# A change to a kernel

A Trainium2 kernel in raw Bass. Each change is traced through the code before it is run; then its result is given, and at the end why.

## The inputs

From the reference program:

~~~python
kernel_name = 'mk_adj_preln_d2_adj_128_8f1b4a'
~~~

The reference program's inputs, by name, type and shape:

~~~text
x: float32 [16, 1024, 128]
adj: float32 [1024, 1024]
L0_gnn_weight: float32 [128, 128]
L0_gnn_bias: float32 [128]
L1_gnn_w3_w: float32 [128, 256]
L1_gnn_w3_b: float32 [128]
L1_gnn_u3_w: float32 [128, 128]
L1_gnn_u3_b: float32 [128]
L1_gnn_w4_w: float32 [128, 256]
L1_gnn_w4_b: float32 [128]
L1_gnn_w5_w: float32 [128, 256]
L1_gnn_w5_b: float32 [128]
L1_gnn_u5_w: float32 [128, 128]
L1_gnn_u5_b: float32 [128]
~~~

## The kernel

This version passes the check below. Parts that the changes do not touch are left out, as marked.

~~~python
import concourse.bass as bass
from concourse import mybir
from contextlib import ExitStack
def gnn_kernel(nc, x, adj, w0, b0, w3, b3, u3, c3, w4, b4, w5, b5, u5, c5, out):
    F32 = mybir.dt.float32
    F16 = mybir.dt.float16
    I32 = mybir.dt.int32
    ACT = mybir.ActivationFunctionType
    ALU = mybir.AluOpType
    BATCHES, NODES, D = x.shape
    P = 128
    BLOCKS = NODES // P
    HALF = NODES // 2
    HB = BLOCKS // 2
# ... lines 15 to 18 left out
    EPS = 1e-5
    K_A0, K_S1, K_S2, K_A1, K_S3, K_B1, K_S4 = range(7)
# ... lines 21 to 27 stand in the diff
    SIDES = (slice(0, 4, 3), slice(1, 3))
    SCALE16 = 1024.0
# ... lines 30 to 41 left out
    with ctx:
# ... lines 43 to 50 left out
        t_hi = sb("t_hi", [P, KS, HB, HALF], F16)
        t_lo = sb("t_lo", [P, KS, HB, HALF], F16)
# ... lines 53 to 58 left out
        ones = sb("ones", [P, P])
        block_max = sb("block_max", [P, BLOCKS])
        tops = sb("tops", [P, 2])
        top_diag = sb("top_diag", [P, 2, P])
        top = sb("top", [P, 2])
# ... lines 64 to 84 left out
        t2_rows = s16[:, :, :, :].rearrange("p s q n -> p (s q n)").bitcast(F32).rearrange(
            "p (b q k) -> p b q k", b=HB, k=HB)
        nx_hi = sb("nx_hi", [P, 8, HB, D], F16)
        nx_lo = sb("nx_lo", [P, 8, HB, D], F16)
        ny_hi = sb("ny_hi", [P, 8, HB, D], F16)
# ... lines 90 to 98 stand in the diff
        m_hi = sb("m_hi", [P, 4, HALF], F16)
        m_lo = sb("m_lo", [P, 4, HALF], F16)
        rh = sb("rh", [P, 4, HALF])
        m_sum = rh
# ... lines 103 to 108 stand in the diff
        rstd = two("rstd", [P, 2 * BLOCKS])
        var_eps = two("var_eps", [P, 2 * BLOCKS])
        newton = two("newton", [P, 2 * BLOCKS])
        shift = two("shift", [P, 2 * BLOCKS])
        ps_a, ps_b, ps_c = bank("ps_a"), bank("ps_b"), bank("ps_c")
# ... lines 114 to 117 left out
        L_BANK = {0: ps_v[0], 3: ps_v[1], 2: ps_u[0], 1: ps_u[1]}
        END_BANK = {0: ps_u[0], 3: ps_u[1], 2: ps_u[2], 1: ps_a}
# ... lines 120 to 125 stand in the diff
        b0_in = sem("b0_in")
        adj_in_done = [sem(f"adj_in_done{k}") for k in range(BLOCKS)]
# ... lines 128 to 130 left out
        top_ready = sem("top_ready")
# ... lines 132 to 135 left out
        wT_done = sem("wT_done")
        w_hi_done = sem("w_hi_done")
        w_lo_done = sem("w_lo_done")
        bias_done = sem("bias_done")
        adjT_done = sem("adjT_done")
        t_sum_done = sem("t_sum_done")
        t_hi_done = sem("t_hi_done")
        t_lo_done = sem("t_lo_done")
# ... lines 144 to 151 left out
        prod_done = sem("prod_done")
# ... lines 153 to 155 left out
        l0_done = sem("l0_done")
        end_done = sem("end_done")
        evac_done = sem("evac_done")
        m_hi_done = sem("m_hi_done")
# ... lines 160 to 166 left out
        n_hi_done = [sem(f"n_hi_done{layer}") for layer in range(2)]
        c_done = sem("c_done")
        m_lo_done = sem("m_lo_done")
# ... lines 170 to 177 left out
        x1_ready = sem("x1_ready")
# ... lines 179 to 181 left out
        n_sum_done = [sem(f"n_sum_done{layer}") for layer in range(2)]
        n_lo_done = [sem(f"n_lo_done{layer}") for layer in range(2)]
# ... lines 184 to 187 left out
        def quarter(t, q):
            return t[:, HB * q:HB * (q + 1), :]
        def flat(t):
            return t.rearrange("p b d -> p (b d)")
        def rows(t, b0_, k0):
# ... lines 193 to 200 stand in the diff
            layer(0, 0)
            layer(0, 1)
# ... lines 203 to 227 left out
            return ROUNDS * p + 2 + 2 * t + slot + (slot + 1 if t == END and not final(p) else 0)
        def g_layer(p, slot):
# ... lines 230 to 235 stand in the diff
        def sums_made(s):
            p, t, slot = step_of(s)
# ... lines 238 to 240 left out
        def moments(e, p, layer, slot):
# ... lines 242 to 244 left out
            def wait_apart(done):
                e.wait_ge(op, c + done)
                e.sem_inc(moment_asked, 1)
# ... lines 248 to 271 left out
                e.tensor_tensor(r[:, :], r[:, :], t[:, :], op=ALU.mult).then_inc(op, 1)
            e.wait_ge(op, c + MOMENT_OPS - 1)
# ... lines 274 to 282 stand in the diff
                if p > 1:
# ... lines 284 to 293 stand in the diff
        block = ctx.enter_context(nc.Block())
        @block.sync
        def _(sp):
            def batches(p, slot):
                return slice(4 * p + 2 * slot, 4 * p + 2 * slot + 2)
# ... lines 299 to 305 stand in the diff
                             x_dram[:, batches(p, slot), :]).then_inc(x_loaded[n % 4], 16)
            def store(p, slot):
                n = n_layer(p, slot)
                sp.wait_ge(out_ready, 2 * n + 2)
                sp.dma_start(out_dram[:, batches(p, slot), :],
                             xr[n % 4].rearrange("p (n b) d -> p n (b d)", n=2)
                             ).then_inc(stored[n % 4], 16)
            def turn(p, t, slot, g):
                s, e = n_step(p, t, slot), n_sum(p, t, slot)
                if t == 0 and slot == 0:
                    for k in range(2):
                        sp.wait_ge(first_in[1][k], 4 * 16 * (p + 1))
# ... lines 318 to 395 left out
        def _(pool):
# ... lines 397 to 401 left out
            def scale_weights():
# ... lines 403 to 422 left out
                for w, by, also in ((WZR, GATES, m_inv[:, :]), (WR, GATES, m_inv[:, :]), (WV, CAND, m_inv[:, :]),
                                    (UZR, GATES, 1.0 / SCALE16), (UV, CAND, 1.0 / SCALE16)):
                    last = nc.gpsimd.tensor_scalar(w_raw[:, w, :], w_raw[:, w, :], w_scale[:, by:by + 1], also,
# ... lines 426 to 437 left out
        def _(pe):
            pe.wait_ge(ident_done, 2)
            def transpose_rows(k, js=range(HB)):
                for j in js:
                    unit = HB * T_RANK[k] + j
# ... lines 443 to 449 stand in the diff
                    for i in range(HB):
                        last = nc.tensor.transpose(ps_adj[unit % len(ps_adj)][:, i * P:(i + 1) * P],
                                                   T_ROWS[k][:, j, :, i], ident[:, :])
# ... lines 453 to 458 stand in the diff
                last.then_inc(wT_done, 1)
            def block_product(k, a_hi, a_lo, js=range(HB)):
                opens, o = k in OPENS, P_BANK[k]
                for j in js:
                    for n, (a, b) in enumerate(((a_hi, t_hi), (a_hi, t_lo), (a_lo, t_hi))):
                        last = nc.tensor.matmul(o[:, :], a[:, PLACE[k], j, :], b[:, k, j, :],
                                                start=(opens and j == 0 and n == 0), stop=(j == HB - 1 and n == 2),
                                                skip_group_check=not opens)
# ... lines 467 to 473 stand in the diff
                elif k == K_S2:
                    pe.wait_ge(evac_done, 3 * g + 1)
                elif k == K_S3:
                    pe.wait_ge(evac_done, 3 * g + 2)
                elif k == K_B1:
# ... lines 479 to 484 stand in the diff
                n = n_layer(p, slot)
                if js[0] == 0:
                    bank_free(g_layer(p, slot), k)
                    pe.wait_ge(n_hi_done[0], split_count(n, k))
                    pe.wait_ge(n_lo_done[0], split_count(n, k))
                block_product(k, ny_hi, ny_lo, js)
            def rest_of_layer(p, slot):
                layer_product(p, slot, K_S1)
                layer_product(p, slot, K_S2)
                layer_product(p, slot, K_A1, range(HB // 2))
                layer_product(p, slot, K_S3)
                layer_product(p, slot, K_A1, range(HB // 2, HB))
                layer_product(p, slot, K_B1)
# ... lines 498 to 503 stand in the diff
                    pe.wait_ge(n_lo_done[1], split_count(n, k))
# ... lines 505 to 518 left out
            def r_product(g, q):
                pe.wait_ge(m_hi_done, 4 * g + POS[q] + 1)
                pe.wait_ge(m_lo_done, 4 * g + POS[q] + 1)
                product(U_BANK[q], WR, m_hi, m_lo, q, start=False).then_inc(r_done, 1)
            def z_product(s, q):
                pe.wait_ge(r_ready, 4 * s + POS[q] + 1)
                product(U_BANK[q], WZR, m_hi, m_lo, q, start=False, reopen=True).then_inc(z_done, 1)
            def v_product(s, q):
                if 4 * s + POS[q] >= 2:
                    pe.wait_ge(cand_ready, 4 * s + POS[q] - 1)
                product(V_BANK[q], WV, m_hi, m_lo, q, stop=False)
                pe.wait_ge(rh_hi_done, 4 * s + POS[q] + 1)
                pe.wait_ge(rh_lo_done, 4 * s + POS[q] + 1)
# ... lines 532 to 539 stand in the diff
                    nc.tensor.matmul(out_block, m_hi[:, q, c], w_hi[:, L0, :], start=True, stop=False)
# ... lines 541 to 584 stand in the diff
                    v_product(s, 2)
                    v_product(s, 1)
                    rest_of_layer(p, slot)
            def step(p, t, slot):
                g, s, before = g_step(p, t, slot), n_step(p, t, slot), layer_before(p, t, slot)
                step_product(p, t, slot, K_A0)
# ... lines 591 to 593 left out
                else:
# ... lines 595 to 600 stand in the diff
                step_product(p, t, slot, K_S2)
                step_product(p, t, slot, K_A1)
                step_product(p, t, slot, K_S3)
# ... lines 604 to 608 left out
                if before is not None:
                    pe.wait_ge(x1_ready, 4 * n_layer(*before) + 4)
# ... lines 611 to 634 left out
            for q in QUARTERS:
                pe.wait_ge(h_ready, 2 * s + 1 + POS[q] // 2)
                for k in range(HB):
                    last = nc.tensor.transpose(END_BANK[q][:, k * P:(k + 1) * P], h[1][:, q, k * P:(k + 1) * P],
                                               ident[:, :])
                last.then_inc(end_done, 1)
        @block.scalar
        def _(act):
            act.dma_start(w_raw[:, L0, :], w0).then_inc(w0_in, 16)
            nc.scalar.preload_act_table(ACT.Sigmoid)
            act.wait_ge(adj_in_done[HB - 1], 16)
            for n, w in enumerate((w3, w4, w5)):
                act.dma_start(w_in[:, 2 * n:2 * n + 2, :], w.rearrange("o (a c) -> o a c", a=2)
                              ).then_inc(weights_in, 16)
            for k, w in ((UZR, u3), (UV, u5)):
                act.dma_start(w_raw[:, k, :], w).then_inc(weights_in, 16)
# ... lines 651 to 661 stand in the diff
                act.wait_ge(w0_in, 16)
                nc.scalar.activation(w_hi[:, L0, :], w_raw[:, L0, :], ACT.Identity, scale=top_scale[:, 1:2]
                                     ).then_inc(w_hi_done, 1)
            def round_turned_weights():
                act.wait_ge(wT_done, 1)
                nc.scalar.activation(w_hi[:, 1:5, :].rearrange("p k d -> p (k d)"), ps_u[0][:, :], ACT.Copy)
                nc.scalar.activation(w_hi[:, 5, :], ps_u[1][:, 0:D], ACT.Copy).then_inc(w_hi_done, 1)
            def ysc_free(p, layer, slot):
                if layer == 0 and slot == 0 and p > 0:
                    act.wait_ge(n_lo_done[1], 4 * n_layer(p - 1, 1) + 4)
                elif layer == 0 and slot == 1:
                    act.wait_ge(n_lo_done[0], 4 * n_layer(p, 0) + 4)
# ... lines 674 to 677 left out
            def normalise(p, layer, slot, quarters=range(4)):
                n = n_layer(p, slot)
                act.wait_ge(moment_op[layer], MOMENT_OPS * (n + 1))
                if quarters[0] == 0:
                    ysc_free(p, layer, slot)
                source = xr[n % 4]
                for q in quarters:
                    for b in range(HB * q, HB * (q + 1)):
                        last = nc.scalar.activation(ysc[:, b, :], source[:, b, :], ACT.Relu,
                                                    bias=shift[slot][:, b:b + 1], scale=rstd[slot][:, b:b + 1])
                    last.then_inc(y_ready[layer], 1)
            def round_n(p, layer, slot, part):
                n, dest = n_layer(p, slot), (ny_hi, nx_hi)[layer]
                rows4 = ysc[:, :, :].rearrange("p (q b) d -> p q (b d)", q=4)
                dest8 = dest[:, :, :, :].rearrange("p k b d -> p k (b d)")
                if part < 2:
                    act.wait_ge(y_ready[layer], 4 * n + 2 * part + 2)
                else:
                    act.wait_ge(n_sum_done[layer], 4 * n + part + 1)
# ... lines 697 to 703 stand in the diff
                                     ).then_inc(h16_hi_done, 1)
            def round_s(p, t, slot, part):
                e = n_sum(p, t, slot)
                act.wait_ge(s_done, 4 * e + 2 * part + 2)
                for k in ((K_S1, K_S2), (K_S3, K_S4))[part]:
                    if e > 0:
                        act.wait_ge(turned_hi[k], 16 * e)
                nc.scalar.activation(s16_hi[:, 2 * part:2 * part + 2, :], state_sum[:, 2 * part:2 * part + 2, :],
                                     ACT.Copy).then_inc(s16_hi_done, 1)
            def evacuate(g, s, n, order=STEP_ORDER):
                k, q = ((K_A0, 0), (K_S2, 1), (K_S3, 3))[n]
# ... lines 715 to 725 stand in the diff
                    act.wait_ge(c_done, 3 * g + {0: 1, 3: 2, 1: 3}[q])
                    source = m_sum[:, q, :]
                nc.scalar.activation(m_hi[:, q, :], source, ACT.Copy, scale=M_SCALE).then_inc(m_hi_done, 1)
            def candidate(s, q):
                act.wait_ge(v_done, 4 * s + POS[q] + 1)
                nc.scalar.activation(cand[:, q, :], V_BANK[q][:, :], ACT.Tanh,
                                     bias=bias[:, BV:BV + 1], scale=w_inv[:, CAND:CAND + 1]).then_inc(cand_ready, 1)
            def sigmoid_r(s, q):
                act.wait_ge(r_done, 4 * s + POS[q] + 1)
# ... lines 735 to 743 left out
            def round_rh(s, q):
                act.wait_ge(rh_done, 4 * s + POS[q] + 1)
                nc.scalar.activation(rh_hi[:, q, :], rh[:, q, :], ACT.Copy).then_inc(rh_hi_done, 1)
            def layer(p, slot):
                g = g_layer(p, slot)
                if p == 0 and slot == 0:
                    normalise(0, 0, 0)
# ... lines 751 to 791 stand in the diff
                    s = n_step(p - 1, t, other)
# ... lines 793 to 795 left out
                    evacuate(g, s + 1, 0, LAYER_ORDER)
# ... lines 797 to 816 left out
            def step(p, t, slot):
# ... lines 818 to 902 left out
                if steps_ahead(p, t, slot, 3, 1):
                    round_n(p + 1, 0, 0, 3)
                if steps_ahead(p, t, slot, END, 1):
                    round_n(p + 1, 1, 0, 3)
# ... lines 907 to 912 stand in the diff
                candidate(s, q)
        @block.vector
        def _(dve):
            def block_top(b):
                dve.wait_ge(adj_in_done[b], 16)
                last = nc.vector.tensor_reduce(block_max[:, b:b + 1], adj_in[:, b, :], axis=mybir.AxisListType.X,
                                               op=ALU.max, apply_absolute_value=True)
                if b == BLOCKS - 1:
                    last.then_inc(top_op, 1)
            def top_factors():
# ... lines 923 to 929 left out
                dve.wait_ge(ident_done, 2)
# ... lines 931 to 939 stand in the diff
                                        ALU.mult, ALU.max).then_inc(top_op, 1)
# ... lines 941 to 947 left out
                nc.vector.tensor_scalar(l0_inv[:, :], top_inv[:, 0:1], 2.0 ** -M_EXP, top_inv[:, 1:2],
                                        ALU.mult, ALU.mult).then_inc(top_ready, 1)
            def sum_rows(k):
                if k == K_S1:
                    dve.wait_ge(adjT_done, HB)
                    nc.vector.tensor_sub(A11, A21, A11).then_inc(t_sum_done, 1)
                elif k == K_S2:
# ... lines 955 to 970 stand in the diff
                        ).then_inc(t_lo_done, 1)
            def sum_weights():
                dve.wait_ge(weights_in, 5 * 16)
                nc.vector.tensor_add(w_raw[:, WZR:WV + 1, :], w_in[:, 0:6:2, :], w_in[:, 1:6:2, :]
                                     ).then_inc(w_sum, 1)
                dve.wait_ge(w_sum, 1)
                nc.vector.tensor_sub(w_raw[:, WZR, :], w_raw[:, WZR, :], w_raw[:, WR, :]).then_inc(w_sum, 1)
                dve.wait_ge(w_sum, 2)
                nc.vector.tensor_reduce(w_max[:, :], w_raw[:, WZR:UV + 1, :], axis=mybir.AxisListType.X, op=ALU.max,
                                        apply_absolute_value=True).then_inc(w_maxed, 1)
# ... lines 981 to 985 left out
            def rest_weights():
                dve.wait_ge(w_hi_done, 1)
                nc.vector.scalar_tensor_tensor(out=w_lo[:, L0, :], in0=w_raw[:, L0, :], scalar=top_scale[:, 1:2],
                                               in1=w_hi[:, L0, :], op0=ALU.mult, op1=ALU.subtract
                                               ).then_inc(w_lo_done, 1)
# ... lines 991 to 995 left out
            def statistics0(p, slot):
                n = n_layer(p, slot)
                source = xr[n % 4]
                dve.wait_ge(x_loaded[n % 4], 16 * (n // 4 + 1))
                for b in range(2 * BLOCKS):
                    last = nc.vector.bn_stats(stats[slot][:, b, :], source[:, b, :])
                last.then_inc(stats_done[0], 1)
            def bias_x(p, slot):
                n = n_layer(p, slot)
                dve.wait_ge(b0_in, 16)
                dve.wait_ge(y_ready[0], 4 * n + 4)
                nc.vector.tensor_add(xr[n % 4], xr[n % 4], b0_rows[:, :].unsqueeze(1).to_broadcast([P, 2 * BLOCKS, D])
                                     ).then_inc(x_biased, 1)
            def layer_sum(p, slot):
                n = n_layer(p, slot)
                x1 = xr[n % 4]
                dve.wait_ge(x_biased, n + 1)
                def quarter_stats(q):
                    dve.wait_ge(x1_ready, 4 * n + POS[q] + 1)
                    for b in range(HB * q, HB * (q + 1)):
                        last = nc.vector.bn_stats(stats[slot][:, b, :], x1[:, b, :])
                    if POS[q] == 3:
                        last.then_inc(stats_done[1], 1)
                for k, q in enumerate(QUARTERS):
                    dve.wait_ge(l0_done, 4 * n + POS[q] + 1)
                    nc.vector.scalar_tensor_tensor(out=flat(quarter(x1, q)), in0=L_BANK[q][:, :], scalar=l0_inv[:, :],
                                                   in1=flat(quarter(x1, q)), op0=ALU.mult, op1=ALU.add
                                                   ).then_inc(x1_ready, 1)
                    if k > 0:
                        quarter_stats(QUARTERS[k - 1])
                quarter_stats(QUARTERS[3])
            def rest_n(p, layer, slot, part):
                n, hi, lo = n_layer(p, slot), (ny_hi, nx_hi)[layer], (ny_lo, nx_lo)[layer]
# ... lines 1029 to 1040 stand in the diff
                if 0 in parts:
                    dve.wait_ge(n_lo_done[layer], 4 * n + 2)
                    if layer == 0:
                        dve.wait_ge(y_ready[0], 4 * n + 4)
                    nc.vector.tensor_add(b1, b0_, b1).then_inc(done, 1)
                    nc.vector.tensor_sub(b0_, a0, b0_).then_inc(done, 1)
                if 1 in parts:
                    dve.wait_ge(done, 4 * n + 1)
                    nc.vector.tensor_sub(a0, b1, a0).then_inc(done, 1)
                    dve.wait_ge(done, 4 * n + 3)
                    nc.vector.tensor_sub(a1, a1, a0).then_inc(done, 1)
            def first_h(p, slot):
                for k in range(2):
                    part = (slice(None), slice(2 * k, 2 * k + 2), slice(None))
                    dve.wait_ge(first_in[slot][k], 4 * 16 * (p + 1))
                    nc.vector.tensor_add(h[slot][part], h16_hi[slot][part], h16_lo[slot][part]
                                         ).then_inc(h_first_done, 1)
            def sum_m(g, q, order=STEP_ORDER):
                k, bank_in, evac = {0: (K_A1, ps_b, 1), 3: (K_S3, ps_c, 3), 1: (K_S4, ps_c, 2)}[q]
                dve.wait_ge(evac_done, 3 * g + evac)
# ... lines 1061 to 1068 stand in the diff
                part = (slice(None), SIDES[side], slice(None))
                dve.wait_ge(cand_ready, 4 * s + 2 * side + 2)
                nc.vector.scalar_tensor_tensor(out=cand[part], in0=cand[part], scalar=SCALE16, in1=h[slot][part],
# ... lines 1072 to 1074 left out
                nc.vector.tensor_mul(cand[part], cand[part], z[part]).then_inc(zdiff_done, 1)
                dve.wait_ge(zdiff_done, 2 * s + side + 1)
                nc.vector.tensor_add(h[slot][part], h[slot][part], cand[part]).then_inc(h_ready, 1)
            def rest_h16(s, slot, side):
                part = (slice(None), SIDES[side], slice(None))
# ... lines 1080 to 1108 left out
            def output(p, slot, high, batch):
                n = n_layer(p, slot)
                x1 = xr[n % 4][:, BLOCKS * batch:BLOCKS * (batch + 1), :].rearrange("p b d -> p (b d)")
                part = (n16_hi if high else n16_lo)[slot][:, 2 * batch:2 * batch + 2, :, :].rearrange("p q b d -> p (q b d)")
                dve.wait_ge((end_hi_in if high else end_lo_in)[batch], 2 * 16 * (n + 1))
                if high:
                    dve.wait_ge(out_lo_ready, 2 * n + batch + 1)
                nc.vector.scalar_tensor_tensor(out=x1, in0=part, scalar=1.0 / SCALE16, in1=x1, op0=ALU.mult,
                                               op1=ALU.add).then_inc(out_ready if high else out_lo_ready, 1)
            def layer(p, slot):
                g = g_layer(p, slot)
                if p == 0 and slot == 0:
                    statistics0(0, 0)
                    for b in range(BLOCKS):
                        block_top(b)
# ... lines 1124 to 1172 stand in the diff
                    s, e = n_step(p - 1, t, other), n_sum(p - 1, t, other)
                    if slot == 1:
                        rest_n(p, 0, 1, 2)
# ... lines 1176 to 1198 left out
            def step(p, t, slot):
# ... lines 1200 to 1293 left out
                if p > 0 and t == 1 and slot == 0:
                    for high in (False, True):
                        for batch in range(2):
                            output(p - 1, 1, high, batch)
                if first0 and p == 0:
# ... lines 1299 to 1304 stand in the diff
            new_state(s, 1, 1)
            for q in QUARTERS:
                dve.wait_ge(end_done, POS[q] + 1)
# ... lines 1308 to 1328 left out
~~~

## The check

Each version is built for the chip and then run in the instruction-level simulator with its race detector on. The run must end, and the outputs must be finite and agree with the reference within bounds. A version can fail by a data race, a semaphore race, a deadlock, NaN or inf, wrong values, a read of memory that it has not written, or a refusal by the build. The simulator fills memory that was never written with NaN and refuses most reads of bytes that still belong to an earlier tile.

## Change 1, to the kernel above

~~~diff
--- before.py
+++ after.py
@@ -21,7 +21,9 @@
     KS = 7
     STEP_ORDER = (K_A0, K_S1, K_S2, K_A1, K_S3, K_B1, K_S4)
     LAYER_ORDER = (K_A0, K_S1, K_S2, K_S3, K_A1, K_B1, K_S4)
-    START_ORDER = (K_A0, K_A1, K_S1, K_S2, K_S3, K_B1, K_S4)
+    K_Y12 = KS
+    DIRECT = ((0, K_A0, K_A1), (2, K_A0, K_A1), (3, K_Y12, K_S4), (1, K_Y12, K_S4))
+    DIRECT_RANK = {0: 0, 2: 1, 3: 2, 1: 3}
     PLACE = {K_A0: 0, K_A1: 1, K_B1: 3, K_S2: 4, K_S4: 5, K_S3: 6, K_S1: 7}
     QUARTERS = (0, 3, 2, 1)
     POS = {0: 0, 3: 1, 2: 2, 1: 3}
@@ -90,9 +92,6 @@
         ny_lo = sb("ny_lo", [P, 8, HB, D], F16)
         n16_hi = [ny_hi[:, 4 * k:4 * k + 4, :, :] for k in range(2)]
         n16_lo = [ny_lo[:, 4 * k:4 * k + 4, :, :] for k in range(2)]
-        w_room = nx_hi[:, :, :, :].rearrange("p k b d -> p (k b d)").bitcast(F32)
-        w_raw = w_room[:, 0:6 * D].rearrange("p (k d) -> p k d", d=D)
-        w_in = w_room[:, 6 * D:12 * D].rearrange("p (k d) -> p k d", d=D)
         xr = [sb(f"xr{k}", [P, 2 * BLOCKS, D])[:, :, :] for k in range(3)]
         xr.append(area[:, 3, :, :].rearrange("p q n -> p (q n)").rearrange("p (b d) -> p b d", d=D))
         ysc = sb("ysc", [P, 2 * BLOCKS, D])
@@ -103,6 +102,8 @@
         cand = rh
         rh_hi = sb("rh_hi", [P, 4, HALF], F16)
         rh_lo = sb("rh_lo", [P, 4, HALF], F16)
+        w_raw, w_in = (half[:, :, :].rearrange("p q n -> p (q n)").bitcast(F32)[:, 0:6 * D].rearrange(
+            "p (k d) -> p k d", d=D) for half in (rh_hi, rh_lo))
         stats = two("stats", [P, 2 * BLOCKS, 6])
         mean = two("mean", [P, 2 * BLOCKS])
         gap = two("gap", [P, 2 * BLOCKS])
@@ -120,6 +121,8 @@
         ps_adj = ps_u + ps_v
         P_BANK = {K_A0: ps_a, K_S1: ps_c, K_S2: ps_a, K_A1: ps_b, K_S3: ps_a, K_B1: ps_a, K_S4: ps_c}
         OPENS = (K_A0, K_S1, K_A1)
+        def direct_bank(g, q):
+            return (ps_a, ps_b, ps_c)[(DIRECT_RANK[q] + g) % 3]
         w0_in = sem("w0_in")
         weights_in = sem("weights_in")
         biases_in = sem("biases_in")
@@ -193,8 +196,10 @@
             return t[:, b0_:b0_ + HB, :].rearrange("p b (q k) -> p b q k", k=BLOCKS)[:, :, :, k0:k0 + HB]
         A11, A12 = rows(adj_in, 0, 0), rows(adj_in, 0, HB)
         A21, A22 = rows(adj_in, HB, 0), rows(adj_in, HB, HB)
-        T_ROWS = {K_A0: A11, K_A1: A12, K_S4: A22, K_S1: A11, K_S2: t2_rows, K_S3: A21, K_B1: A12}
-        T_ORDER = (K_A0, K_A1, K_S4, K_S1, K_S2, K_S3, K_B1)
+        T_ROWS = {K_A0: A11, K_A1: A12, K_Y12: A21, K_S4: A22, K_S1: A11, K_S2: t2_rows, K_S3: A21, K_B1: A12}
+        T_ORDER = (K_A0, K_A1, K_Y12, K_S4, K_S1, K_S2, K_S3, K_B1)
+        T_PLACE = {k: k for k in range(KS)}
+        T_PLACE[K_Y12] = K_B1
         T_RANK = {k: n for n, k in enumerate(T_ORDER)}
         T_SUMMED = {K_S1: 1, K_S2: 2, K_S3: 3, K_B1: 4}
         def all_rounds(layer, step):
@@ -230,6 +235,8 @@
             return slot if p == 0 else ROUNDS * (p - 1) + 10 + 2 * slot
         def made(g, k, order=STEP_ORDER):
             return KS * g + order.index(k) + 1
+        def made_direct(g, q):
+            return KS * (g + 1) if DIRECT_RANK[q] == 3 else KS * g + DIRECT_RANK[q] + 1
         def step_of(s):
             p, rest = divmod(s, 2 * STEPS)
             return p, rest // 2, rest % 2
@@ -274,9 +281,7 @@
             e.tensor_tensor(shift[slot][:, :], mean[slot][:, :], r[:, :], op=ALU.mult).then_inc(op, 1)
         def n_place_free(e, p, layer, slot, part):
             ks = ((K_A0, K_A1), (K_B1,), (K_S1, K_S2), (K_S3, K_S4))[part]
-            if layer == 0 and slot == 1 and p == 0:
-                e.wait_ge(prod_done, max(made(0, k, START_ORDER) for k in ks))
-            elif layer == 0 and slot == 1:
+            if layer == 0 and slot == 1 and p > 0:
                 e.wait_ge(prod_done, max(made(g_layer(p, 0), k, LAYER_ORDER) for k in ks))
             elif layer == 0 and p > 0:
                 e.wait_ge(prod_done, KS * (g_layer(p - 1, 1) + 1))
@@ -284,10 +289,7 @@
                     e.wait_ge(out_ready, 4 * (p - 1))
             elif layer == 1 and slot == 0 and p > 0:
                 e.wait_ge(prod_done, max(made(g_step(p - 1, END, 1), k) for k in ks))
-            elif layer == 1 and slot == 0:
-                e.wait_ge(wT_done, 1)
-                e.wait_ge(w_lo_done, 1)
-            elif layer == 1:
+            elif layer == 1 and slot == 1:
                 e.wait_ge(prod_done, max(made(g_step(p, 0, 0), k) for k in ks))
                 if part < 2:
                     e.wait_ge(first_in[0][part], 4 * 16 * (p + 1))
@@ -299,7 +301,7 @@
             def load_x(p, slot):
                 n = n_layer(p, slot)
                 if n == 3:
-                    sp.wait_ge(t_lo_done, KS * HB)
+                    sp.wait_ge(t_lo_done, (KS + 1) * HB)
                 if n >= 4:
                     sp.wait_ge(stored[n % 4], 16 * (n // 4))
                 sp.dma_start(xr[n % 4].rearrange("p (n b) d -> p n (b d)", n=2),
@@ -443,7 +445,7 @@
                     if k in T_SUMMED:
                         pe.wait_ge(t_sum_done, T_SUMMED[k])
                     else:
-                        pe.wait_ge(adj_in_done[j + (HB if k == K_S4 else 0)], 16)
+                        pe.wait_ge(adj_in_done[j + (HB if k in (K_Y12, K_S4) else 0)], 16)
                     if unit >= len(ps_adj):
                         pe.wait_ge(t_hi_done, unit - len(ps_adj) + 1)
                         pe.wait_ge(t_lo_done, unit - len(ps_adj) + 1)
@@ -453,6 +455,7 @@
                     last.then_inc(adjT_done, 1)
             def transpose_weights():
                 pe.wait_ge(w_scaled, 1)
+                pe.wait_ge(t_lo_done, (KS + 1) * HB)
                 for k in range(1, 6):
                     last = nc.tensor.transpose(ps_u[k // 5][:, (k - 1) % 4 * D:((k - 1) % 4 + 1) * D],
                                                w_raw[:, k, :], ident[:, :])
@@ -467,7 +470,9 @@
                 if js[-1] == HB - 1:
                     last.then_inc(prod_done, 1)
             def bank_free(g, k):
-                if k == K_A0 and g > 0:
+                if k == K_A0 and g == 2:
+                    pe.wait_ge(m_lo_done, 4 * g)
+                elif k == K_A0 and g > 0:
                     pe.wait_ge(m_lo_done, 4 * (g - 1) + 1 + POS[2])
                 elif k == K_S1 and g > 0:
                     pe.wait_ge(c_done, 3 * g)
@@ -479,6 +484,24 @@
                     pe.wait_ge(evac_done, 3 * g + 3)
                 elif k == K_S4:
                     pe.wait_ge(c_done, 3 * g + 2)
+            def direct_product(g, q):
+                o = direct_bank(g, q)
+                if g == 0 and DIRECT_RANK[q] == 3:
+                    pe.wait_ge(m_lo_done, 1)
+                elif g == 1:
+                    pe.wait_ge(m_lo_done, DIRECT_RANK[q] + 2)
+                batch = q // 2
+                for half, k in enumerate(DIRECT[DIRECT_RANK[q]][1:]):
+                    pe.wait_ge(t_hi_done, HB * (T_RANK[k] + 1))
+                    pe.wait_ge(t_lo_done, HB * (T_RANK[k] + 1))
+                    pe.wait_ge(n_hi_done[0], 4 * g + 2 * batch + 2)
+                    pe.wait_ge(n_lo_done[0], 4 * g + 2 * batch + 2)
+                    for j in range(HB):
+                        for n, (a, b) in enumerate(((ny_hi, t_hi), (ny_hi, t_lo), (ny_lo, t_hi))):
+                            last = nc.tensor.matmul(o[:, :], a[:, 4 * g + q - q % 2 + half, j, :],
+                                                    b[:, T_PLACE[k], j, :], start=(half == 0 and j == 0 and n == 0),
+                                                    stop=(half == 1 and j == HB - 1 and n == 2))
+                last.then_inc(prod_done, KS - 3 if DIRECT_RANK[q] == 3 else 1)
             def split_count(n, k):
                 return 4 * n + {K_A0: 1, K_A1: 1, K_B1: 2, K_S1: 3, K_S2: 3, K_S3: 4, K_S4: 4}[k]
             def layer_product(p, slot, k, js=range(HB)):
@@ -498,6 +521,9 @@
                 layer_product(p, slot, K_S4)
             def step_product(p, t, slot, k):
                 bank_free(g_step(p, t, slot), k)
+                if p == 0 and t == 0 and slot == 0:
+                    pe.wait_ge(t_hi_done, HB * (T_RANK[k] + 1))
+                    pe.wait_ge(t_lo_done, HB * (T_RANK[k] + 1))
                 if t == 0:
                     n = n_layer(p, slot)
                     pe.wait_ge(n_hi_done[1], split_count(n, k))
@@ -532,8 +558,8 @@
                 product(V_BANK[q], UV, rh_hi, rh_lo, q, start=False).then_inc(v_done, 1)
             def layer_out(p, slot, q):
                 g, n = g_layer(p, slot), n_layer(p, slot)
-                pe.wait_ge(m_hi_done, 4 * g + POS[q] + 1)
-                pe.wait_ge(m_lo_done, 4 * g + POS[q] + 1)
+                pe.wait_ge(m_hi_done, 4 * g + (4 if p == 0 else POS[q] + 1))
+                pe.wait_ge(m_lo_done, 4 * g + (4 if p == 0 else POS[q] + 1))
                 for k in range(HB):
                     c = slice(k * P, (k + 1) * P)
                     out_block = L_BANK[q][:, k * D:(k + 1) * D]
@@ -541,44 +567,39 @@
                     nc.tensor.matmul(out_block, m_hi[:, q, c], w_lo[:, L0, :], start=False, stop=False)
                     last = nc.tensor.matmul(out_block, m_lo[:, q, c], w_hi[:, L0, :], start=False, stop=True)
                 last.then_inc(l0_done, 1)
-            def transposed(k):
-                pe.wait_ge(t_hi_done, HB * (T_RANK[k] + 1))
-                pe.wait_ge(t_lo_done, HB * (T_RANK[k] + 1))
             def layer(p, slot):
                 if p == 0 and slot == 0:
                     transpose_rows(K_A0)
                     transpose_rows(K_A1, range(1))
                     pe.wait_ge(top_op, 4)
-                    nc.tensor.matmul(ps_a[:, 0:2 * P], ones[:, :], top_diag[:, :, :].rearrange("p k n -> p (k n)"),
+                    nc.tensor.matmul(ps_c[:, 0:2 * P], ones[:, :], top_diag[:, :, :].rearrange("p k n -> p (k n)"),
                                      start=True, stop=True).then_inc(top_spread, 1)
                     transpose_rows(K_A1, range(1, HB))
+                    direct_product(0, 0)
+                    transpose_rows(K_Y12)
+                    pe.wait_ge(top_ready, 1)
+                    direct_product(0, 2)
                     transpose_rows(K_S4)
-                    transposed(K_A0)
-                    pe.wait_ge(top_ready, 1)
-                    layer_product(0, 0, K_A0)
+                    direct_product(0, 3)
                     transpose_rows(K_S1)
-                    transposed(K_A1)
-                    layer_product(0, 0, K_A1)
-                    transpose_rows(K_S2)
-                    transposed(K_S1)
-                    layer_product(0, 0, K_S1)
-                    transpose_rows(K_S3)
-                    transposed(K_S2)
-                    layer_product(0, 0, K_S2)
-                    transpose_rows(K_B1)
-                    transposed(K_S3)
-                    layer_product(0, 0, K_S3)
-                    transposed(K_B1)
-                    layer_product(0, 0, K_B1)
-                    layer_product(0, 0, K_S4)
-                    transpose_weights()
+                    direct_product(0, 1)
+                    transpose_rows(K_S2, range(2))
                 elif p == 0:
-                    layer_product(0, 1, K_A0)
-                    pe.wait_ge(w_hi_done, 2)
-                    pe.wait_ge(w_lo_done, 2)
+                    direct_product(1, 0)
+                    pe.wait_ge(w_hi_done, 1)
+                    pe.wait_ge(w_lo_done, 1)
+                    pe.wait_ge(t_hi_done, HB * (T_RANK[K_S1] + 1) + 2)
+                    pe.wait_ge(t_lo_done, HB * (T_RANK[K_S1] + 1) + 2)
                     for q in QUARTERS:
                         layer_out(0, 0, q)
-                    rest_of_layer(0, 1)
+                    direct_product(1, 2)
+                    direct_product(1, 3)
+                    pe.wait_ge(x1_ready, 4)
+                    transpose_rows(K_S2, range(2, HB))
+                    transpose_rows(K_S3)
+                    direct_product(1, 1)
+                    transpose_rows(K_B1)
+                    transpose_weights()
                 else:
                     s = n_step(p - 1, END, 0) if slot == 1 else n_step(p - 1, END - 1, 1)
                     layer_product(p, slot, K_A0)
@@ -595,6 +616,9 @@
                     if s > 0:
                         pe.wait_ge(cand_ready, 4 * s)
                         pe.wait_ge(z_ready, 4 * s)
+                    if p == 0 and t == 0:
+                        pe.wait_ge(w_hi_done, 2)
+                        pe.wait_ge(w_lo_done, 2)
                     for q in QUARTERS:
                         layer_out(*before, q)
                 step_product(p, t, slot, K_S1)
@@ -651,11 +675,13 @@
             for n, v in enumerate((b3, c3, b4, b5, c5)):
                 act.dma_start(bias_in[:, n:n + 1], v.rearrange("(d a) -> d a", a=1)).then_inc(biases_in, 16)
             act.dma_start(b0_rows[:, :], b0.partition_broadcast(P)).then_inc(b0_in, 16)
-            def round_rows(k):
-                for j in range(HB):
+            def round_rows(k, js=range(HB)):
+                for j in js:
                     unit = HB * T_RANK[k] + j
                     act.wait_ge(adjT_done, unit + 1)
-                    nc.scalar.activation(t_hi[:, k, :, j * P:(j + 1) * P],
+                    if k == K_B1 and j == 0:
+                        act.wait_ge(prod_done, 2 * KS)
+                    nc.scalar.activation(t_hi[:, T_PLACE[k], :, j * P:(j + 1) * P],
                                          ps_adj[unit % len(ps_adj)][:, :].rearrange("p (i q) -> p i q", q=P),
                                          ACT.Identity, scale=top_scale[:, 0:1]).then_inc(t_hi_done, 1)
             def round_weights():
@@ -697,7 +723,10 @@
                 n_place_free(act, p, layer, slot, part)
                 at = ((slice(0, 2), slice(0, 2)), (slice(3, 4), slice(3, 4)) if layer == 0 else
                       (slice(2, 4), slice(2, 4)), (slice(0, 4, 3), slice(4, 8, 3)), (slice(1, 3), slice(5, 7)))[part]
-                nc.scalar.activation(dest8[:, at[1], :], rows4[:, at[0], :], ACT.Copy).then_inc(n_hi_done[layer], 1)
+                if layer == 0 and p == 0:
+                    at = (slice(2 * part, 2 * part + 2), slice(4 * slot + 2 * part, 4 * slot + 2 * part + 2))
+                nc.scalar.activation(dest8[:, at[1], :], rows4[:, at[0], :], ACT.Copy
+                                     ).then_inc(n_hi_done[layer], 2 if layer == 0 and p == 0 else 1)
             def round_h(s, slot, side):
                 act.wait_ge(h_ready, 2 * s + side + 1)
                 nc.scalar.activation(h16_hi[slot][:, SIDES[side], :], h[slot][:, SIDES[side], :], ACT.Copy
@@ -715,11 +744,16 @@
                 act.wait_ge(prod_done, made(g, k, order))
                 if s > 0:
                     act.wait_ge(h_ready, 2 * (s - 1) + 1 + POS[q] // 2)
-                if g > 0:
+                if g > 2:
                     act.wait_ge(m_lo_done, 4 * (g - 1) + POS[q] + 1)
                 nc.scalar.activation(m_sum[:, q, :], ps_a[:, :], ACT.Copy).then_inc(evac_done, 1)
             def round_m(g, q, order=STEP_ORDER):
-                if q == 2:
+                if g < 2:
+                    if g == 1:
+                        act.wait_ge(l0_done, POS[q] + 1)
+                    act.wait_ge(prod_done, made_direct(g, q))
+                    source = direct_bank(g, q)[:, :]
+                elif q == 2:
                     act.wait_ge(prod_done, made(g, K_B1, order))
                     source = ps_a[:, :]
                 else:
@@ -751,41 +785,36 @@
                     act.wait_ge(top_ready, 1)
                     round_rows(K_A0)
                     round_n(0, 0, 0, 0)
+                    round_rows(K_A1)
                     round_n(0, 0, 0, 1)
-                    round_rows(K_A1)
+                    round_rows(K_Y12)
                     round_rows(K_S4)
-                    round_n(0, 0, 0, 2)
-                    round_n(0, 0, 0, 3)
                     round_weights()
+                    round_m(g, 0)
+                    normalise(0, 0, 1, range(2))
+                    round_m(g, 2)
+                    round_n(0, 0, 1, 0)
                     round_rows(K_S1)
-                    evacuate(g, 0, 0, START_ORDER)
-                    round_rows(K_S2)
+                    normalise(0, 0, 1, range(2, 4))
+                    round_m(g, 3)
+                    round_n(0, 0, 1, 1)
+                    round_m(g, 1)
+                elif p == 0:
+                    for j in range(HB):
+                        round_rows(K_S2, [j])
+                        if j == 1:
+                            round_m(g, 0)
+                            round_m(g, 2)
+                            round_m(g, 3)
+                            normalise(0, 1, 0, range(2))
                     round_rows(K_S3)
-                    evacuate(g, 0, 1, START_ORDER)
+                    normalise(0, 1, 0, range(2, 4))
+                    round_n(0, 1, 0, 0)
+                    round_m(g, 1)
+                    round_n(0, 1, 0, 1)
                     round_rows(K_B1)
-                    normalise(0, 0, 1)
-                    evacuate(g, 0, 2, START_ORDER)
-                    round_m(g, 0, START_ORDER)
-                    round_n(0, 0, 1, 0)
-                    round_m(g, 3, START_ORDER)
-                    round_m(g, 2, START_ORDER)
-                    round_n(0, 0, 1, 1)
-                    round_n(0, 0, 1, 2)
-                    round_m(g, 1, START_ORDER)
                     round_turned_weights()
-                    round_n(0, 0, 1, 3)
                     act.wait_ge(bias_done, 1)
-                elif p == 0:
-                    evacuate(g, 0, 0)
-                    evacuate(g, 0, 1, LAYER_ORDER)
-                    evacuate(g, 0, 2, LAYER_ORDER)
-                    round_m(g, 0, LAYER_ORDER)
-                    round_m(g, 3, LAYER_ORDER)
-                    normalise(0, 1, 0)
-                    round_n(0, 1, 0, 0)
-                    round_n(0, 1, 0, 1)
-                    round_m(g, 2, LAYER_ORDER)
-                    round_m(g, 1, LAYER_ORDER)
                     round_n(0, 1, 0, 2)
                 else:
                     t, other = (END, 0) if slot == 1 else (END - 1, 1)
@@ -907,6 +936,7 @@
                 if first0 and p == 0:
                     round_n(p, 1, 1, 0)
                     round_n(p, 1, 1, 1)
+            act.sem_inc(evac_done, 6)
             all_rounds(layer, step)
             s = n_step(GROUPS - 1, END, 1)
             for q in (3, 2, 1):
@@ -931,9 +961,8 @@
                 for k in range(2):
                     nc.vector.tensor_scalar(top_diag[:, k, :], ident[:, :], tops[:, k:k + 1], None, ALU.mult
                                             ).then_inc(top_op, 1)
-                sum_rows(K_S1)
                 dve.wait_ge(top_spread, 1)
-                nc.vector.tensor_reduce(top[:, :], ps_a[:, 0:2 * P].rearrange("p (k n) -> p k n", k=2),
+                nc.vector.tensor_reduce(top[:, :], ps_c[:, 0:2 * P].rearrange("p (k n) -> p k n", k=2),
                                         axis=mybir.AxisListType.X, op=ALU.max).then_inc(top_op, 1)
                 dve.wait_ge(top_op, 5)
                 nc.vector.tensor_scalar(top_exp[:, :], top[:, :].bitcast(I32), 1.0 / EXP_UNIT, LEAST_EXP,
@@ -955,16 +984,17 @@
                     dve.wait_ge(t_sum_done, 1)
                     nc.vector.tensor_sub(t2_rows, A22, A11).then_inc(t_sum_done, 1)
                 elif k == K_S3:
+                    dve.wait_ge(adjT_done, 3 * HB)
                     nc.vector.tensor_sub(A21, A22, A21).then_inc(t_sum_done, 1)
                 else:
                     dve.wait_ge(adjT_done, 2 * HB)
                     dve.wait_ge(t_sum_done, 2)
                     nc.vector.tensor_sub(A12, A12, t2_rows).then_inc(t_sum_done, 1)
-            def rest_rows(k):
-                for j in range(HB):
+            def rest_rows(k, js=range(HB)):
+                for j in js:
                     unit = HB * T_RANK[k] + j
                     dve.wait_ge(t_hi_done, unit + 1)
-                    part = (slice(None), k, slice(None), slice(j * P, (j + 1) * P))
+                    part = (slice(None), T_PLACE[k], slice(None), slice(j * P, (j + 1) * P))
                     nc.vector.scalar_tensor_tensor(
                         out=t_lo[part], in0=ps_adj[unit % len(ps_adj)][:, :].rearrange("p (i q) -> p i q", q=P),
                         scalar=top_scale[:, 0:1], in1=t_hi[part], op0=ALU.mult, op1=ALU.subtract
@@ -1029,12 +1059,14 @@
                 rows4 = ysc[:, :, :].rearrange("p (q b) d -> p q (b d)", q=4)
                 hi8 = hi[:, :, :, :].rearrange("p k b d -> p k (b d)")
                 lo8 = lo[:, :, :, :].rearrange("p k b d -> p k (b d)")
-                dve.wait_ge(n_hi_done[layer], 4 * n + part + 1)
+                dve.wait_ge(n_hi_done[layer], 4 * n + (2 * part + 2 if layer == 0 and p == 0 else part + 1))
                 n_place_free(dve, p, layer, slot, part)
                 at = ((slice(0, 2), slice(0, 2)), (slice(3, 4), slice(3, 4)) if layer == 0 else
                       (slice(2, 4), slice(2, 4)), (slice(0, 4, 3), slice(4, 8, 3)), (slice(1, 3), slice(5, 7)))[part]
+                if layer == 0 and p == 0:
+                    at = (slice(2 * part, 2 * part + 2), slice(4 * slot + 2 * part, 4 * slot + 2 * part + 2))
                 nc.vector.tensor_sub(lo8[:, at[1], :], rows4[:, at[0], :], hi8[:, at[1], :]
-                                     ).then_inc(n_lo_done[layer], 1)
+                                     ).then_inc(n_lo_done[layer], 2 if layer == 0 and p == 0 else 1)
             def sum_n(p, layer, slot, parts=range(2)):
                 n, done = n_layer(p, slot), n_sum_done[layer]
                 a0, a1, b0_, b1 = (flat(quarter(ysc, q)) for q in range(4))
@@ -1061,8 +1093,10 @@
                 dve.wait_ge(prod_done, made(g, k, order))
                 nc.vector.tensor_add(m_sum[:, q, :], bank_in[:, :], m_sum[:, q, :]).then_inc(c_done, 1)
             def rest_m(g, q):
-                dve.wait_ge(m_hi_done, 4 * g + POS[q] + 1)
+                dve.wait_ge(m_hi_done, 4 * g + (DIRECT_RANK if g < 2 else POS)[q] + 1)
                 source = ps_a[:, :] if q == 2 else m_sum[:, q, :]
+                if g < 2:
+                    source = direct_bank(g, q)[:, :]
                 nc.vector.scalar_tensor_tensor(out=m_lo[:, q, :], in0=source, scalar=M_SCALE, in1=m_hi[:, q, :],
                                                op0=ALU.mult, op1=ALU.subtract).then_inc(m_lo_done, 1)
             def new_state(s, slot, side):
@@ -1124,49 +1158,40 @@
                     top_factors()
                     rest_rows(K_A0)
                     rest_n(0, 0, 0, 0)
+                    rest_rows(K_A1)
                     rest_n(0, 0, 0, 1)
-                    rest_rows(K_A1)
-                    sum_n(0, 0, 0)
+                    statistics0(0, 1)
+                    rest_rows(K_Y12)
+                    rest_rows(K_S4)
+                    rest_weights()
+                    rest_m(g, 0)
+                    sum_rows(K_S1)
+                    rest_m(g, 2)
                     sum_rows(K_S2)
-                    rest_rows(K_S4)
-                    rest_n(0, 0, 0, 2)
-                    rest_n(0, 0, 0, 3)
                     rest_rows(K_S1)
-                    sum_rows(K_S3)
-                    statistics0(0, 1)
-                    rest_weights()
-                    rest_rows(K_S2)
-                    sum_rows(K_B1)
-                    rest_rows(K_S3)
-                    sum_weights()
-                    rest_rows(K_B1)
-                    sum_m(g, 0, START_ORDER)
-                    rest_m(g, 0)
-                    sum_m(g, 3, START_ORDER)
                     rest_n(0, 0, 1, 0)
                     rest_m(g, 3)
+                    rest_n(0, 0, 1, 1)
+                    bias_x(0, 0)
+                    rest_m(g, 1)
+                    sum_weights()
+                elif p == 0:
+                    rest_rows(K_S2, range(2))
+                    rest_m(g, 0)
+                    layer_sum(0, 0)
                     rest_m(g, 2)
-                    rest_n(0, 0, 1, 1)
-                    sum_n(0, 0, 1)
-                    sum_m(g, 1, START_ORDER)
-                    rest_n(0, 0, 1, 2)
+                    sum_rows(K_S3)
+                    rest_m(g, 3)
+                    sum_rows(K_B1)
+                    rest_rows(K_S2, range(2, HB))
+                    rest_rows(K_S3)
                     rest_m(g, 1)
+                    rest_n(0, 1, 0, 0)
+                    rest_n(0, 1, 0, 1)
+                    rest_rows(K_B1)
+                    sum_n(0, 1, 0)
                     sum_biases()
                     rest_turned_weights()
-                    rest_n(0, 0, 1, 3)
-                elif p == 0:
-                    bias_x(0, 0)
-                    layer_sum(0, 0)
-                    sum_m(g, 0, LAYER_ORDER)
-                    sum_m(g, 3, LAYER_ORDER)
-                    rest_m(g, 0)
-                    rest_m(g, 3)
-                    rest_n(0, 1, 0, 0)
-                    rest_n(0, 1, 0, 1)
-                    rest_m(g, 2)
-                    sum_m(g, 1, LAYER_ORDER)
-                    rest_m(g, 1)
-                    sum_n(0, 1, 0)
                     rest_n(0, 1, 0, 2)
                 else:
                     t, other = (END, 0) if slot == 1 else (END - 1, 1)
@@ -1299,6 +1324,8 @@
                     rest_n(p, 1, 1, 0)
                     rest_n(p, 1, 1, 1)
                     sum_n(p, 1, 1)
+            dve.sem_inc(c_done, 6)
+            dve.sem_inc(n_sum_done[0], 8)
             all_rounds(layer, step)
             s, n = n_step(GROUPS - 1, END, 1), n_layer(GROUPS - 1, 1)
             new_state(s, 1, 0)
~~~

### Trace

1. Hunks in order.
   - Constants: `START_ORDER` goes; `K_Y12 = 7`, `DIRECT`, `DIRECT_RANK` come.
   - `w_raw`, `w_in` move from `nx_hi` to `rh_hi`, `rh_lo`.
   - `direct_bank` rotates ps_a, ps_b, ps_c.
   - `T_ROWS`, `T_ORDER` gain Y12 (A21), stored in slot `K_B1` of t_hi/t_lo.
   - `made_direct`; `n_place_free` loses its p=0 waits.
   - SP waits t_lo_done 32 for x load 3.
   - PE: Y12 input waits, `transpose_weights` wait, `bank_free` for g=2, `direct_product`, t waits in the first step, `layer_out` counts, new p=0 layer order, w waits in the first step.
   - ACT: `round_rows` subsets and prod_done wait, `round_n` by pairs (+2), `evacuate` g > 2, `round_m` direct, new order, `sem_inc(evac_done, 6)`.
   - DVE: top in ps_c, K_S1 sum moved, S3 wait, `rest_n`, `rest_m`, new order, `sem_inc` of c_done by 6 and n_sum_done[0] by 8.

2. Sizes. A bank holds 512 fp32 and is filled by HB transposes of 128, so HB=4, BLOCKS=8, HALF=512. `flat(quarter)` fills one bank, so D=128. `rh_hi` holds 2048 fp16 = 4096 bytes = 1024 fp32 per partition; `[:, 0:6 * D]` takes 768. It fits, and no tensor grows.

3. Does the direct product compute the right sum? Quarter q is batch q//2, node half q%2. For q=3, `4 * g + q - q % 2 + half` gives places 2 and 3 (+4g), and t slots Y12 (A21) and S4 (A22): output half 1 of batch 1. For q=0, places 0, 1 with A11, A12. `round_n` puts quarters 2*part..2*part+1 at 4*slot+2*part, so g=1 reads 4..7. The four combinations agree with A times y.

4. prod_done. Per group the increments are 1, 1, 1 and KS-3=4, so 7 after g=0 and 14 after g=1. `made_direct` gives 1, 2, 3, 7, then 8, 9, 10, 14. PE issues in order 0, 2, 3, 1, matching the ranks. Group 2 starts from 14, as `made` expects.

5. PSUM banks. g=0: q0 a, q2 b, q3 c, q1 a. g=1: q0 b, q2 c, q3 a, q1 b. Rank 3 of g=0 waits m_lo_done 1. g=1 waits 2, 3, 4, 5, in each case the DVE read of the bank's last tenant. `rest_m` runs 0, 2, 3, 1, so those counts name the right reads. The top spread in ps_c is read before top_ready, and PE waits `top_ready` before q3 writes c. Group 2 opens ps_a after m_lo_done 8, which frees all three. By the Trainium skill's PSUM page engines must be kept apart by bank; every pair is ordered.

6. Transpose units: A0 0-3, A1 4-7, Y12 8-11, S4 12-15, S1 16-19, S2 20-23, S3 24-27, B1 28-31, on unit % 5. Before `layer_out(0, 0)`, units 0-21 are consumed: t counts 4*5+2=22. Its banks are ps_v[0] (last unit 18), ps_v[1] (19), ps_u[0] (20), ps_u[1] (21), all free. Unit 22 uses ps_u[2], unit 23 ps_v[0]; `pe.wait_ge(x1_ready, 4)` releases the L banks first. `transpose_weights` waits t_lo_done 32. Does the second `layer_out` overwrite ps_u before the weights are read? `w_hi_done, 2` and `w_lo_done, 2` precede it. Closed.

7. Slot K_B1 of t: Y12 is read by q3 and q1 in both groups. ACT writes B1 only after prod_done 14, the last of these; DVE's t_lo write follows t_hi_done 29. Step products of B1 wait t counts 32. Ordered.

8. Adjacency in-place sums. S1 changes A11 after adjT_done 4. S3 changes A21, now also transposed raw for Y12, and waits 3*HB=12, the last Y12 unit. S1's read of raw A21 is earlier on DVE, and `sum_rows(K_S2)` waits t_sum_done 1 between the two. B1 changes A12 after adjT_done 8 and t_sum_done 2. `T_SUMMED` 1..4 matches the DVE order S1, S2, S3, B1.

9. Can the first layer deadlock?
   - PE `direct_product(0, 0)` needs t 8 and n 2; ACT supplies A0, n part 0, A1. Units 5-7 need t 1..3, after top_spread behind unit 4: good.
   - Y12, S4 and direct 2, 3 need only rows, `top_ready` and n part 1.
   - S1 needs t_sum_done 1; DVE reaches it after `rest_m(g, 0)`, which needs prod_done 1. ACT rounds m 0, m 2, S1, m 3, m 1.
   - DVE's n part for slot 1 needs n_hi_done 6, which ACT gives before S1. No cycle.

10. Second layer. PE: direct 0 (prod 8), t 22, needing S2 units 20 and 21; ACT and DVE both start with these. `layer_out` waits m counts 4, met in the first layer. ACT m 0 waits l0_done 1, m 2 waits 3, m 3 waits 2. DVE: m 0, layer_sum (l0_done 1..4), m 2, S3 sum, m 3, B1 sum. PE then makes units 22, 23, 24-27; unit 27 needs t 23, given once ACT has normalised two quarters from layer_sum's statistics. Direct 1 needs m_lo_done 5; ACT reaches m 1 after S3 and round_n part 0. B1 units need t 24..27. Then weights, wT_done, w_hi_done 2, w_lo_done 2. All advance.

11. m_hi reuse: g=1 overwrites quarter q only after that quarter's l0_done; m_lo follows m_hi_done. For g=2, `evacuate` drops its wait, but g=1 never uses m_sum, so there is no reader. `round_m` at g=2 follows products issued after `layer_out(0, 1)`, and the Trainium skill's TensorE page says matmuls complete in program order.

12. ysc: slot 1's normalise waits n_lo_done[0] 4; two increments of 2 from n=0 reach exactly 4. Layer 1's normalise needs statistics that DVE issues after slot 1's `rest_n`. `bias_x` changes xr[0] after y_ready 4. Closed.

13. Compensating increments. The skipped work is 3 evacuations and 3 sums per group, and 4 n sums per layer: 6, 6 and 8. They come before every other increment of those semaphores on the same engine. First real thresholds are 7, 7 and 9; PE's `c_done` 6 is met by the lone increment of 6. The Trainium skill's main page states compute semaphores step by 1, so the steps of 2 and 4 are a small doubt; the counts themselves are exact.

14. Weights in `rh_hi`, `rh_lo`: does `round_rh` overwrite w_raw early? It needs r_ready work behind PE's weight transposes, which follow w_scaled. w_in is last read in `sum_weights`, before w_maxed. `nx_hi` no longer holds weights, so the removed wT_done waits guard nothing.

15. Later A21 reads: `xr[3]` lies in `area`, guarded by t_lo_done 32. Other tensors in `area`, and SP's turn DMAs, stand in left-out lines; an early h16 landing cannot be decided there.

16. Forecast: no certain fault. The riskiest new access is the t_hi slot K_B1 rewrite, closed by `act.wait_ge(prod_done, 2 * KS)`. Residual risk lies in unseen aliases of `area` and the larger increments. The version is expected to pass.

Verdict before the run: it passes the check (chance of passing: 83 in 100).

### Result

The version passed the check. It also gave the right result on a Trainium2 chip.

## Why change 1 passed

A near version failed with a data race:

~~~text
PsumBankConflict: PSUM bank conflict (core 0): PE WRITE(ps_u0) and the earlier Activation READ(ps_u0) both use PSUM bank 3, partitions 0-31, and nothing orders them: the earlier instruction is Activation instruction #108 and engine PE is only synchronized with Activation instructions through #107.
Prior Instruction I-11695 : ACT Activation wait:S[wT_done]>=1 out=[dt.float16@w_hi_set+128:[[768, 128], [1, 512]]] in=[dt.float32@ps_u0_set:[[512, 128], [1, 512]], 0, 1, 0] func=ActivationFunctionType.Copy 
[cut]
~~~

From that version to this one:

~~~diff
--- before.py
+++ after.py
@@ -617,4 +617,7 @@
                         pe.wait_ge(cand_ready, 4 * s)
                         pe.wait_ge(z_ready, 4 * s)
+                    if p == 0 and t == 0:
+                        pe.wait_ge(w_hi_done, 2)
+                        pe.wait_ge(w_lo_done, 2)
                     for q in QUARTERS:
                         layer_out(*before, q)
@@ -747,4 +750,6 @@
             def round_m(g, q, order=STEP_ORDER):
                 if g < 2:
+                    if g == 1:
+                        act.wait_ge(l0_done, POS[q] + 1)
                     act.wait_ge(prod_done, made_direct(g, q))
                     source = direct_bank(g, q)[:, :]
@@ -796,8 +801,8 @@
                     round_m(g, 1)
                 elif p == 0:
-                    round_m(g, 0)
                     for j in range(HB):
                         round_rows(K_S2, [j])
                         if j == 1:
+                            round_m(g, 0)
                             round_m(g, 2)
                             round_m(g, 3)
@@ -1172,6 +1177,6 @@
                     sum_weights()
                 elif p == 0:
+                    rest_rows(K_S2, range(2))
                     rest_m(g, 0)
-                    rest_rows(K_S2, range(2))
                     layer_sum(0, 0)
                     rest_m(g, 2)
@@ -1321,4 +1326,5 @@
                     sum_n(p, 1, 1)
             dve.sem_inc(c_done, 6)
+            dve.sem_inc(n_sum_done[0], 8)
             all_rounds(layer, step)
             s, n = n_step(GROUPS - 1, END, 1), n_layer(GROUPS - 1, 1)
~~~

The place most easily broken is `layer_out(0, 1)` inside the first step. `L_BANK = {0: ps_v[0], 3: ps_v[1], 2: ps_u[0], 1: ps_u[1]}` makes quarters 2 and 1 write the banks where `transpose_weights` has just left the turned weights. ACT reads those banks in `round_turned_weights`.

Before that `layer_out`, `transpose_weights` holds PE for `t_lo_done` 32. That covers every `round_rows`, but not the two copies issued after them. The `K_A0` product needs `n_hi_done[1]` only at 1, given by `round_n(0, 1, 0, 0)`, which ACT also issues before the copies.

The near version lacked `pe.wait_ge(w_hi_done, 2)` and `pe.wait_ge(w_lo_done, 2)`. Its message names ACT instruction #108, waiting on `wT_done`, writing 512 elements of `w_hi` from `ps_u0`. That is the first copy. PE was synchronized only through #107, likely the last `round_rows(K_B1)`. The PE write is likely `layer_out` of quarter 2.

The second increment of `w_hi_done` sits on the later copy from `ps_u[1]`, so count 2 covers both ACT reads. The deciding rule is in the message and the Trainium skill's PSUM page: two engines on one bank and quadrant must be ordered. The `w_lo_done` half is not shown by any run.

The trace in hindsight. The forecast was right. Step 6 decided it: it asked whether the second `layer_out` could overwrite `ps_u` and closed that with `w_hi_done, 2` and `w_lo_done, 2`, the very lines the near version lacked. The last step named the `K_B1` slot as riskiest, while the run points to this bank.

Recounted: 22 for `t_hi_done` before `layer_out(0, 0)`, 32 transposed units, `prod_done` 7 and 14, skipped counts 6, 6 and 8.

Step 13's doubt over steps of 2 and 4 is settled for these instructions by the simulator and the chip run. Step 15 rested on left-out lines about `area`; the pass shows no fault there in the simulator's run.

To carry over. When a reordering puts a PE transpose and a later matmul into the same PSUM bank, check that PE waits for the last copy out of that bank, and that the count reaches the increment on that copy or on a later copy of the same engine rather than an earlier one.
